# Attention groups processed in reverse order (3, 2, 1, 0), with a rewritten planner that sets the lead of the max work and splits the weighing between the Vector and GpSimd engines by modelled time

A Trainium2 kernel in raw Bass, reviewed for correctness before it was run.

## The reference

~~~python
import numpy as np
import jax
import jax.numpy as jnp
def _softmax(x, axis=-1):
    return jax.nn.softmax(x, axis=axis)
def _gelu(x):
    return jax.nn.gelu(x, approximate=True)
def _silu(x):
    return jax.nn.silu(x)
def _sigmoid(x):
    return jax.nn.sigmoid(x)
def _layernorm(x, axis=-1, eps=1e-05):
    m = jnp.mean(x, axis=axis, keepdims=True)
    v = jnp.var(x, axis=axis, keepdims=True)
    return (x - m) / jnp.sqrt(v + eps)
def _scatter_add(tgt, idx, src, axis=0):
    return tgt.at[idx].add(src)
def _segment_sum(src, seg, n):
    return jax.ops.segment_sum(src, seg, n)
kernel_name = 'mk_prb_d1_jaxref_r8_c27448'
def setup_inputs(seed: int=0):
    np.random.seed(seed)
    _w = jnp.asarray
    def _L0_attn_setup():
        import jax, jax.numpy as jnp
        import numpy as np
        EMBED_DIM = 128
        NUM_HEADS = 16
        HEAD_DIM = EMBED_DIM // NUM_HEADS
        ALPHA = 1.0
        def _power_law_mask(seq_len, dtype):
            pos = jnp.arange(seq_len)
            delta = pos[None, :] - pos[:, None]
            log_d = jnp.log(jnp.maximum(delta, 0).astype(jnp.float32) + 1.0)
            mask = jnp.where(delta > 0, (-ALPHA * log_d).astype(dtype), jnp.zeros((), dtype))
            mask = jnp.where(delta < 0, jnp.asarray(-jnp.inf, dtype), mask)
            return mask
        key = jax.random.key(seed)
        k1, k2, k3 = jax.random.split(key, 3)
        B, S, D = (2, 256, EMBED_DIM)
        hidden_states = jax.random.normal(k1, (B, S, D), dtype=jnp.float32)
        w_attn = jax.random.normal(k2, (D, 3 * D), dtype=jnp.float32) * D ** (-0.5)
        b_attn = jnp.zeros((3 * D,), dtype=jnp.float32)
        w_proj = jax.random.normal(k3, (D, D), dtype=jnp.float32) * D ** (-0.5)
        b_proj = jnp.zeros((D,), dtype=jnp.float32)
        return {'hidden_states': hidden_states, 'w_attn': w_attn, 'b_attn': b_attn, 'w_proj': w_proj, 'b_proj': b_proj}
    _L0_attn_in = _L0_attn_setup()
    def _L0_ffn_setup():
        import jax, jax.numpy as jnp
        import numpy as np
        BLOCK = 16
        _GRID = jnp.array([0.0, 0.5, 1.0, 1.5, 2.0, 3.0, 4.0, 6.0], dtype=jnp.float32)
        _MID = jnp.array([0.25, 0.75, 1.25, 1.75, 2.5, 3.5, 5.0], dtype=jnp.float32)
        def fp4_quant_dequant(x):
            shape = x.shape
            xb = x.reshape(shape[:-1] + (shape[-1] // BLOCK, BLOCK))
            scale = jnp.max(jnp.abs(xb), axis=-1, keepdims=True) / 6.0
            scale = jnp.maximum(scale, jnp.float32(1e-12))
            xn = xb / scale
            idx = jnp.searchsorted(_MID, jnp.abs(xn))
            q = _GRID[idx] * jnp.sign(xn) * scale
            return q.reshape(shape)
        def fp4_linear(x, w):
            xq = fp4_quant_dequant(x)
            wq = fp4_quant_dequant(w)
            return jnp.einsum('bsk,nk->bsn', xq, wq)
        key = jax.random.key(seed)
        k1, k2, k3, k4 = jax.random.split(key, 4)
        H, I = (128, 352)
        x = jax.random.normal(k1, (4, 512, H), dtype=jnp.float32)
        w_gate = jax.random.normal(k2, (I, H), dtype=jnp.float32) * 0.02
        w_up = jax.random.normal(k3, (I, H), dtype=jnp.float32) * 0.02
        w_down = jax.random.normal(k4, (H, I), dtype=jnp.float32) * 0.02
        return {'x': x, 'w_gate': w_gate, 'w_up': w_up, 'w_down': w_down}
    _L0_ffn_in = _L0_ffn_setup()
    _d = {'L0_attn_hidden_states': _L0_attn_in['hidden_states'], 'L0_attn_w_attn': _L0_attn_in['w_attn'], 'L0_attn_b_attn': _L0_attn_in['b_attn'], 'L0_attn_w_proj': _L0_attn_in['w_proj'], 'L0_attn_b_proj': _L0_attn_in['b_proj'], 'L0_ffn_w_gate': _L0_ffn_in['w_gate'], 'L0_ffn_w_up': _L0_ffn_in['w_up'], 'L0_ffn_w_down': _L0_ffn_in['w_down']}
    _x0 = _d['L0_attn_hidden_states']
    _d['L0_attn_hidden_states'] = jax.random.normal(jax.random.fold_in(jax.random.key(seed), 1), (1, 2048, 128), dtype=_x0.dtype)
    del _x0
    return _d
def reference(L0_attn_hidden_states, L0_attn_w_attn, L0_attn_b_attn, L0_attn_w_proj, L0_attn_b_proj, L0_ffn_w_gate, L0_ffn_w_up, L0_ffn_w_down):
    def _L0_attn_ref(hidden_states, w_attn, b_attn, w_proj, b_proj):
        import jax, jax.numpy as jnp
        import numpy as np
        EMBED_DIM = 128
        NUM_HEADS = 16
        HEAD_DIM = EMBED_DIM // NUM_HEADS
        ALPHA = 1.0
        def _power_law_mask(seq_len, dtype):
            pos = jnp.arange(seq_len)
            delta = pos[None, :] - pos[:, None]
            log_d = jnp.log(jnp.maximum(delta, 0).astype(jnp.float32) + 1.0)
            mask = jnp.where(delta > 0, (-ALPHA * log_d).astype(dtype), jnp.zeros((), dtype))
            mask = jnp.where(delta < 0, jnp.asarray(-jnp.inf, dtype), mask)
            return mask
        B, S, D = hidden_states.shape
        H, hd = (NUM_HEADS, HEAD_DIM)
        scaling = hd ** (-0.5)
        qkv = hidden_states @ w_attn + b_attn
        q, k, v = jnp.split(qkv, 3, axis=-1)
        q = q.reshape(B, S, H, hd).transpose(0, 2, 1, 3)
        k = k.reshape(B, S, H, hd).transpose(0, 2, 1, 3)
        v = v.reshape(B, S, H, hd).transpose(0, 2, 1, 3)
        scores = jnp.einsum('bhqd,bhkd->bhqk', q, k) * scaling
        scores = scores + _power_law_mask(S, scores.dtype)[None, None]
        attn = jax.nn.softmax(scores, axis=-1)
        out = jnp.einsum('bhqk,bhkd->bhqd', attn, v)
        out = out.transpose(0, 2, 1, 3).reshape(B, S, D)
        out = out @ w_proj + b_proj
        return out
    def _L0_ffn_ref(x, w_gate, w_up, w_down):
        import jax, jax.numpy as jnp
        import numpy as np
        BLOCK = 16
        _GRID = jnp.array([0.0, 0.5, 1.0, 1.5, 2.0, 3.0, 4.0, 6.0], dtype=jnp.float32)
        _MID = jnp.array([0.25, 0.75, 1.25, 1.75, 2.5, 3.5, 5.0], dtype=jnp.float32)
        def fp4_quant_dequant(x):
            shape = x.shape
            xb = x.reshape(shape[:-1] + (shape[-1] // BLOCK, BLOCK))
            scale = jnp.max(jnp.abs(xb), axis=-1, keepdims=True) / 6.0
            scale = jnp.maximum(scale, jnp.float32(1e-12))
            xn = xb / scale
            idx = jnp.searchsorted(_MID, jnp.abs(xn))
            q = _GRID[idx] * jnp.sign(xn) * scale
            return q.reshape(shape)
        def fp4_linear(x, w):
            xq = fp4_quant_dequant(x)
            wq = fp4_quant_dequant(w)
            return jnp.einsum('bsk,nk->bsn', xq, wq)
        gate = fp4_linear(x, w_gate)
        y = fp4_linear(x, w_up)
        h = jax.nn.silu(gate) * y
        return fp4_linear(h, w_down)
    x = L0_attn_hidden_states
    xn = _layernorm(x, axis=-1)
    x = x + _L0_attn_ref(xn, L0_attn_w_attn, L0_attn_b_attn, L0_attn_w_proj, L0_attn_b_proj) + _L0_ffn_ref(xn, L0_ffn_w_gate, L0_ffn_w_up, L0_ffn_w_down)
    return x
_drawn_inputs = setup_inputs
def setup_inputs(seed=0):
    import zlib
    import numpy as np
    out = dict(_drawn_inputs(seed))
    spreads = {'L0_attn_b_attn': (0.0, 0.1), 'L0_attn_b_proj': (0.0, 0.1)}
    factors = {'L0_ffn_w_gate': 5.728, 'L0_ffn_w_up': 5.454, 'L0_ffn_w_down': 5.471}
    for name, (base, spread) in spreads.items():
        noise = np.random.default_rng([zlib.crc32(name.encode()), seed]).standard_normal(out[name].shape)
        drawn = base * np.exp(spread * noise) if base else spread * noise
        out[name] = jnp.asarray(drawn.astype(out[name].dtype))
    for name, factor in factors.items():
        out[name] = (out[name] * factor).astype(out[name].dtype)
    return out
~~~

## The kernel before

This version passed the check below.

Parts that the change does not touch are left out, as marked.

~~~python
from contextlib import ExitStack
import concourse.bass as bass
from concourse import mybir
F32 = mybir.dt.float32
BF16 = mybir.dt.bfloat16
I32 = mybir.dt.int32
ALU = mybir.AluOpType
ACT = mybir.ActivationFunctionType
AX_X = mybir.AxisListType.X
P = 128
S, D = 2048, 128
NT = S // P
NH = 16
HD = D // NH
SCALE = float(HD) ** -0.5
GQ = 512
NG = S // GQ
TPG = GQ // P
NQ = NH // 4
PARTS = 3
ROWS = PARTS * PARTS * HD
ROWS_PAD = 96
MROW = ROWS_PAD
F = 352
BLK = 16
FCH = [(0, 128), (128, 128), (256, 96)]
XW = S + 6 * P + F
NB = XW // BLK
VC = HD + 1
RING = 5
SB = 3
WORK = 4
OUT_BANK = 7
LAG = 3
NEG = -1e30
EPS = 1e-5
LIST = P * (S // P + 1)
BELOW_TIE = 1.0 - 3 * 2.0 ** -23
EXPONENT = 0x7F800000
ROUND = 1.5 * 2.0 ** 22
LEAD_STEPS = 5
DVE_SHARE = (1, 3)
def on_vector(n):
    num, den = DVE_SHARE
    return (n + 1) * num // den != n * num // den
def plan():
    units = [(g, hq) for g in range(NG) for hq in range(NQ)]
    steps = [(u, b) for u, (g, _) in enumerate(units) for b in reversed(range(TPG * g, NT))]
    maxes = []
    for u, (g, hq) in enumerate(units):
        for a in range(TPG):
            for j in range(4):
                for c in range(g, NG):
                    work = TPG - a if c == g else TPG
                    maxes.append((("max", u, a, j, c), work))
        maxes.append((("rows", u), 0))
    step_work = [4 * min(b - TPG * units[u][0] + 1, TPG) for u, b in steps]
    unit0 = sum(w for (u, b), w in zip(steps, step_work) if u == 0)
    total = sum(w for _, w in maxes)
    lead = unit0 + LEAD_STEPS * 16
    order, done, ahead = [], 0, 0
    i = 0
    while ahead < lead:
        order.append(maxes[i][0])
        ahead += maxes[i][1]
        i += 1
    late = []
    def due(n, *kinds):
        for at, item in list(late):
            if at <= n and item[0] in kinds:
                order.append(item)
                late.remove((at, item))
    for n in range(len(steps) + LAG + 1):
        goal = ahead
        if n < len(steps):
            done += step_work[n]
            goal = min(done + lead, total)
        start = ahead
        def some_maxes(share):
            nonlocal i, ahead
            while i < len(maxes) and (ahead < start + share * (goal - start) or maxes[i][1] == 0):
                order.append(maxes[i][0])
                ahead += maxes[i][1]
                i += 1
        for j in range(4):
            if n < len(steps):
                order.append(("st",) + steps[n] + (j,))
            some_maxes((j + 1) / 5)
            if j == 0:
                due(n, "evac")
            if j == 1 and 1 <= n <= len(steps):
                order.append(("weigh",) + steps[n - 1])
            if j == 2:
                due(n, "close", "turn", "project")
        if LAG <= n < len(steps) + LAG:
            u, b = steps[n - LAG]
            order.append(("pv", u, b))
            if b == TPG * units[u][0]:
                late.append((n + 1, ("evac", u)))
                late.append((n + 1, ("close", u)))
                if units[u][1] == NQ - 1:
                    late.append((n + 2, ("turn", units[u][0])))
                    late.append((n + 3, ("project", units[u][0])))
        some_maxes(1.0)
    order += [item for _, item in late]
    return units, steps, order
def build(nc, x, w_attn, b_attn, w_proj, b_proj, w_gate, w_up, w_down, out):
    units, steps, order = plan()
    max_items = [o for o in order if o[0] == "max"]
    max_no = {o: n for n, o in enumerate(max_items)}
    step_no = {s: n for n, s in enumerate(steps)}
    work_items = [o for o in order if o[0] in ("max", "rows", "close", "turn", "project")]
    work_no = {o: n for n, o in enumerate(work_items)}
    last_max = {u: max(max_no[o] for o in max_items if o[1] == u) for u in range(len(units))}
    pair_vec = [on_vector(n) for n in range(2 * len(steps))]
    def weighed(n, vec):
        return sum(1 for v in pair_vec[:n] if v == vec)
    def parts_of(u):
        g, hq = units[u]
        return g, hq, len(range(g, NG))
    with ExitStack() as ctx:
        def sb(name, shape, dt):
            return ctx.enter_context(nc.sbuf_tensor(name, shape, dt))
        def sem(name):
            return ctx.enter_context(nc.semaphore(name))
        psum = ctx.enter_context(nc.psum_tensor("psum", [P, 8, 512], F32))
        xin = sb("xin", [P, NT, D], F32)
        xw = sb("xw", [P, XW], F32)
        ring = sb("ring", [P, 8, 2, GQ], F32)
        ring_flat = ring[:].rearrange("p a b c -> p (a b c)")
# ... lines 131 to 133 left out
        kop = sb("kop", [P, NH, S], BF16)
        qop = sb("qop", [P, 2, NH, GQ], BF16)
        fbuf = ring_flat[:, 0:6 * F].rearrange("p (s k f) -> p s k f", s=2, k=3)
        dist = sb("dist", [P, S], F32)
# ... lines 138 to 170 left out
        inv_dram = nc.dram_tensor("inv_dram", [P * (S // P + 1)], F32, kind="Internal").ap()
        rows_dram = nc.dram_tensor("rows_dram", [P * LIST], F32, kind="Internal").ap()
        parts_dram = nc.dram_tensor("parts_dram", [2, PARTS, P, S], BF16, kind="Internal").ap()
# ... lines 174 to 230 left out
        att_ready = sem("att_ready")
        attT_psum = sem("attT_psum")
        attT_ready = sem("attT_ready")
        proj_psum = sem("proj_psum")
        fin_ready = sem("fin_ready")
        stored = sem("stored")
        block = ctx.enter_context(nc.Block())
        def work_bank(n):
            return 3 + n % WORK
        def score_bank(e):
            return e % SB
        x_t = x[0].rearrange("(t p) d -> p t d", p=P)
        out_t = out[0].rearrange("(t p) d -> p t d", p=P)
        N_W = 10
        def load_qop(sp, g):
            cols = slice(GQ * g, GQ * (g + 1))
            if g < 2:
                sp.wait_ge(ones_rows, 1)
            sp.wait_ge(parts_stored[0], 16 * (g + 1))
            for i in range(PARTS):
                for j in range(PARTS):
                    r = HD * (PARTS * i + j)
                    sp.dma_start(qop[r:r + HD, g % 2, :, :],
                                 parts_dram[0, i, :, cols].rearrange("(h d) n -> d h n", d=HD)
                                 ).then_inc(qop_loaded[g], 16)
        def slot(k):
            r = k % (2 * RING)
            if r < 8:
                return ring[:, r]
            return xw[:, 2 * GQ * (r - 8):2 * GQ * (r - 7)].rearrange("p (j n) -> p j n", j=2)
        def weigh(eng, ops, u, b, vec, signal):
            g = units[u][0]
            d = b - TPG * g
            n = P * min(d + 1, TPG)
            s = step_no[(u, b)]
            x0 = S - P - P * d
            for pr in range(2):
                k = 2 * s + pr
                if pair_vec[k] != vec:
                    continue
                eng.wait_ge(exp_done, 2 * k + 2)
# ... lines 272 to 275 left out
        def _(sp):
# ... lines 277 to 279 left out
            sp.dma_start(bqk[:], b_attn[0:2 * D].rearrange("(t p) -> p t", p=P),
                         allow_slow_non_contiguous=True).then_inc(w_loaded, 16)
            sp.dma_start(brow[:, 0:D], b_attn[2 * D:3 * D].rearrange("(a n) -> a n", a=1)).then_inc(w_loaded, 16)
            sp.dma_start(brow[:, D:2 * D], b_proj.rearrange("(a n) -> a n", a=1)).then_inc(w_loaded, 16)
            sp.wait_ge(zeroed, 1)
            for m, w in enumerate((w_gate, w_up)):
                o = S + 3 * P * m
                sp.dma_start(xw[:, o:o + 2 * P].rearrange("p (t k) -> p t k", t=2),
                             w[0:2 * P, :].rearrange("(t p) k -> p t k", p=P)).then_inc(w_loaded, 16)
                sp.dma_start(xw[0:F - 2 * P, o + 2 * P:o + 3 * P], w[2 * P:F, :]).then_inc(w_loaded, 16)
            sp.dma_start(xw[:, S + 6 * P:XW], w_down).then_inc(w_loaded, 16)
            sp.dma_start(wp[:], w_proj).then_inc(w_loaded, 16)
            sp.wait_ge(inv_ready, 1)
            sp.dma_start(inv_dram.rearrange("(p n) -> p n", p=P), invd[:]).then_inc(inv_stored, 16)
            sp.wait_ge(inv_stored, 16)
            sp.dma_start(rows_dram.rearrange("(c y) -> c y", c=P),
                         bass.AP(inv_dram.tensor, 0, [[0, P], [1, LIST]])).then_inc(inv_stored, 16)
            sp.wait_ge(inv_stored, 32)
            sp.dma_start(dist[:], bass.AP(rows_dram.tensor, P - 1, [[LIST - 1, P], [1, S]])).then_inc(dist_loaded, 16)
            for c in range(NG):
                cols = slice(GQ * c, GQ * (c + 1))
                for t in range(2):
                    n = 2 * c + t
                    sp.wait_ge(part3_ready, n + 1)
                    sp.dma_start(parts_dram[t, :, :, cols].rearrange("i p n -> p i n"),
                                 qpart[:, t]).then_inc(parts_stored[t], 16)
                sp.wait_ge(parts_stored[1], 16 * (c + 1))
                if c == 0:
                    sp.wait_ge(ones_rows, 1)
                for i in range(PARTS):
                    for j in range(PARTS):
                        r = HD * (PARTS * i + j)
                        sp.dma_start(kop[r:r + HD, :, cols],
                                     parts_dram[1, j, :, cols].rearrange("(h d) n -> d h n", d=HD)
                                     ).then_inc(kop_loaded[c], 16)
                if c == 0:
                    load_qop(sp, 0)
            sp.wait_ge(parts_stored[0], 16 * NG)
            load_qop(sp, 1)
            for o in order:
                if o[0] == "rows":
                    u = o[1]
                    g, hq, _ = parts_of(u)
                    sp.wait_ge(mT_ready, u + 1)
                    for i in range(PARTS):
                        sp.dma_start(qop[MROW + i:MROW + i + 1, g % 2, 4 * hq:4 * hq + 4, :],
                                     mrow[4 * i:4 * i + 4, u % 2, :]).then_inc(mrow_loaded[u % 2], 16)
                if o[0] == "st" and o[3] == 3 and o[2] == TPG * units[o[1]][0] and units[o[1]][1] == NQ - 1:
                    g = units[o[1]][0]
                    if g + 2 < NG:
                        sp.wait_ge(st_psum, 4 * (step_no[(o[1], o[2])] + 1))
                        load_qop(sp, g + 2)
                if o[0] == "project":
                    g = o[1]
                    sp.wait_ge(fin_ready, g + 1)
                    sp.dma_start(out_t[:, TPG * g:TPG * (g + 1), :],
                                 xin[:, TPG * g:TPG * (g + 1), :]).then_inc(stored, 16)
            sp.wait_ge(stored, 16 * NG)
        @block.gpsimd
        def _(pool):
            g_ = nc.gpsimd
            g_.memset(xw[:, S:S + 6 * P], 0.0).then_inc(zeroed, 1)
            g_.memset(ones[:], 1.0).then_inc(pool_seq, 1)
            g_.memset(identf[:], 0.0).then_inc(pool_seq, 1)
            g_.memset(identb[:], 0.0).then_inc(pool_seq, 1)
            g_.memset(tri_q[:], 0.0).then_inc(pool_seq, 1)
            g_.memset(tri_k[:], 0.0).then_inc(pool_seq, 1)
            g_.memset(mxp[:].rearrange("p a b c -> p (a b c)"), NEG).then_inc(pool_seq, 1)
            pool.wait_ge(pool_seq, 6)
            for m in (identf, identb):
                g_.affine_select(out=m[:], in_=m[:], compare_op=ALU.not_equal, fill=1.0, base=0,
                                 pattern=[[-1, P]], channel_multiplier=1).then_inc(consts_ready, 1)
# ... lines 352 to 361 left out
            pool.wait_ge(pool_seq, 7)
            g_.memset(qop[64:P].rearrange("p s a b -> p (s a b)").bitcast(F32), 0.0).then_inc(pool_seq, 1)
            pool.wait_ge(pool_seq, 8)
            g_.memset(kop[MROW:MROW + PARTS].rearrange("p a b -> p (a b)").bitcast(F32),
# ... lines 366 to 374 left out
            g_.tensor_tensor(qv[:, w].rearrange("p (a b) -> p a b", b=BLK), qv[:, w].rearrange("p (a b) -> p a b", b=BLK),
                             sc[:, wb].rearrange("p (a o) -> p a o", o=1).to_broadcast([P, NB - S // BLK, BLK]),
                             ALU.mult).then_inc(wq_ready, 1)
            for t in range(NT):
                s = t % 2
                pool.wait_ge(fround_ready, t + 1)
# ... lines 381 to 388 left out
            pool.wait_ge(dist_loaded, 16)
            for o in order:
                if o[0] == "weigh":
                    weigh(pool, g_, o[1], o[2], False, weighed_pool)
        @block.scalar
        def _(act):
            a_ = nc.scalar
            act.wait_ge(var_ready, 1)
            a_.activation(st1[:, 3], st1[:, 2], ACT.Sqrt).then_inc(std_ready, 1)
            for c in range(NG):
                act.wait_ge(xnT_psum, c + 1)
                a_.activation(xnT[:, GQ * c:GQ * (c + 1)], psum[:, c, :], ACT.Identity).then_inc(xnT_ready, 1)
            act.wait_ge(w_loaded, 16 * N_W)
            for c in range(NG):
                for t in range(2):
                    n = 2 * c + t
                    act.wait_ge(qkv_psum, 3 * c + t + 1)
                    if c >= 1:
                        act.wait_ge(part3_ready, n - 1)
                    a_.activation(qf[:, t], psum[:, 4 + t, :], ACT.Identity, bias=bqk[:, t:t + 1]).then_inc(qk_f32, 1)
                    act.wait_ge(qk_f32, n + 1)
                    if c >= 1:
                        act.wait_ge(parts_stored[t], 16 * c)
                    a_.activation(qpart[:, t, 0], qf[:, t], ACT.Identity).then_inc(part1_ready, 1)
                    act.wait_ge(rest1_ready, n + 1)
                    a_.activation(qpart[:, t, 1], qr[:, t], ACT.Identity).then_inc(part2_ready, 1)
                act.wait_ge(qkv_psum, 3 * c + 3)
                act.wait_ge(consts_ready, 5)
                for a in range(TPG):
                    ins = a_.activation(
                        vaug[:, TPG * c + a, 0:VC * NH].rearrange("p (h e) -> p h e", e=VC)[:, :, 0:HD],
                        psum[:, 6, P * a:P * (a + 1)].rearrange("p (h d) -> p h d", d=HD), ACT.Identity)
                ins.then_inc(v_ready, 1)
            act.wait_ge(wT_psum, 3)
            a_.activation(wgT[:], psum[:, 7, 0:F], ACT.Identity).then_inc(wT_ready, 1)
            a_.activation(wuT[:], psum[:, 4, 0:F], ACT.Identity).then_inc(wT_ready, 1)
            for m, (_, k) in enumerate(FCH):
                ins = a_.activation(wdT[0:k, m], psum[0:k, 5, P * m:P * (m + 1)], ACT.Identity)
                ins.then_inc(wT_ready, 1)
            for c in range(NG):
                act.wait_ge(xqT_psum, c + 1)
                a_.activation(xqT[:, GQ * c:GQ * (c + 1)], psum[:, c, :], ACT.Identity).then_inc(xqT_ready, 1)
            for t in range(NT + 1):
                if t < NT:
                    act.wait_ge(gu_psum, t + 1)
                    if t >= 2:
                        act.wait_ge(hq_ready, t - 1)
                    a_.activation(fbuf[:, t % 2, 0], psum[:, 2 * (t % 2), 0:F], ACT.Sigmoid).then_inc(eg_ready, 1)
                if t >= 1:
                    q = t - 1
                    act.wait_ge(hT_psum, q + 1)
                    if q >= 2:
                        act.wait_ge(down_psum, q - 1)
                    for m, (_, k) in enumerate(FCH):
                        ins = a_.activation(hT[0:k, q % 2, m], psum[0:k, 4 + q % 2, P * m:P * (m + 1)], ACT.Identity)
                    ins.then_inc(hT_ready, 1)
            for o in order:
                if o[0] == "st":
# ... lines 447 to 449 left out
                    e = 4 * s + j
                    act.wait_ge(st_psum, e + 1)
                    if s >= RING:
                        act.wait_ge(pv_done, s - RING + 1)
                    a_.activation(slot(e // 2)[:, j % 2, 0:n], psum[:, score_bank(e), 0:n],
                                  ACT.Exp, scale=SCALE).then_inc(exp_done, 1)
                if o[0] == "rows":
                    u = o[1]
                    act.wait_ge(mT_psum, u + 1)
                    if u >= 2:
                        act.wait_ge(mrow_loaded[u % 2], 16 * PARTS * (u // 2))
                    w = work_no[o]
                    a_.activation(mrow[:, u % 2, :], psum[0:4 * PARTS, work_bank(w), 0:GQ // 2].bitcast(BF16),
                                  ACT.Identity).then_inc(mT_ready, 1)
                if o[0] == "turn":
                    g = o[1]
                    act.wait_ge(attT_psum, g + 1)
                    if g >= 1:
                        act.wait_ge(proj_psum, g)
                    a_.activation(attT, psum[:, work_bank(work_no[o]), :], ACT.Identity).then_inc(attT_ready, 1)
                if o[0] == "evac":
                    u = o[1]
                    act.wait_ge(pv_done, step_no[(u, TPG * units[u][0])] + 1)
                    if u >= 2:
                        act.wait_ge(att_ready, u - 1)
                    a_.activation(osb[:, u % 2], psum[:, OUT_BANK, :], ACT.Identity).then_inc(o_ready, 1)
        @block.vector
        def _(vec):
            v_ = nc.vector
            count = [0]
            def seq(ins):
                count[0] += 1
                ins.then_inc(vec_seq, 1)
                vec.wait_ge(vec_seq, count[0])
            def spread(ap, n, k):
                return ap.rearrange("p (a o) -> p a o", o=1).to_broadcast([P, n, k])
            xn = xw[:, 0:S].rearrange("p (t d) -> p t d", d=D)
            sq = ring_flat[:, S:2 * S].rearrange("p (t d) -> p t d", d=D)
            vec.wait_ge(x_loaded, 16 * NG)
            seq(v_.tensor_reduce(st1[:, 0], xin[:], AX_X, ALU.add))
            seq(v_.tensor_scalar(st1[:, 1], st1[:, 0], 1.0 / D, None, ALU.mult))
# ... lines 491 to 493 left out
            v_.tensor_scalar(st1[:, 2], st1[:, 0], 1.0 / D, EPS, ALU.mult, ALU.add).then_inc(var_ready, 1)
            vec.wait_ge(std_ready, 1)
            seq(v_.reciprocal(st1[:, 4], st1[:, 3]))
            seq(v_.tensor_tensor(st1[:, 4], st1[:, 4], st1[:, 2], ALU.mult))
            seq(v_.tensor_tensor(st1[:, 5], st1[:, 4], st1[:, 3], ALU.add))
            seq(v_.tensor_scalar(st1[:, 4], st1[:, 5], 0.5, None, ALU.mult))
            seq(v_.reciprocal(st1[:, 5], st1[:, 4]))
            v_.tensor_tensor(xn, xn, spread(st1[:, 5], NT, D), ALU.mult).then_inc(xn_ready, 1)
            vec.wait_ge(iota_ready, 1)
            seq(v_.tensor_copy(invd[:], invd[:].bitcast(I32)))
            seq(v_.tensor_scalar(invd[:], invd[:], 1.0, None, ALU.max))
            v_.reciprocal(invd[:], invd[:]).then_inc(inv_ready, 1)
            vec.wait_ge(w_loaded, 16 * N_W)
            vec.wait_ge(xn_ready, 1)
            blocks = xw[:].rearrange("p (a b) -> p a b", b=BLK)
            seq(v_.tensor_reduce(amax[:], blocks, AX_X, ALU.max, apply_absolute_value=True))
# ... lines 510 to 516 left out
            count[0] -= 1
            vec.wait_ge(round_ready, 1)
            xs = slice(0, S)
            seq(v_.tensor_tensor(qv[:, xs], qv[:, xs], qc[:, xs], ALU.add))
# ... lines 521 to 523 left out
            for n in range(2 * NG):
                t = n % 2
                vec.wait_ge(part1_ready, n + 1)
                v_.tensor_tensor(qr[:, t], qf[:, t], qpart[:, t, 0], ALU.subtract).then_inc(rest1_ready, 1)
                vec.wait_ge(part2_ready, n + 1)
                v_.tensor_tensor(qpart[:, t, 2], qr[:, t], qpart[:, t, 1], ALU.subtract).then_inc(part3_ready, 1)
            fb = F // BLK
            for t in range(NT + 2):
                if t < NT:
                    s = t % 2
                    e, h, v = (fbuf[:, s, i] for i in range(3))
                    c = e
                    vec.wait_ge(eg_ready, t + 1)
                    seq(v_.tensor_tensor(h, psum[:, 2 * s, 0:F], e, ALU.mult))
                    count[0] += 1
                    v_.tensor_tensor(h, h, psum[:, 2 * s + 1, 0:F], ALU.mult).then_inc(gu_used, 1)
                    count[0] -= 1
                    vec.wait_ge(gu_used, t + 1)
                    hb = h.rearrange("p (a b) -> p a b", b=BLK)
                    if t >= 2:
                        vec.wait_ge(hT_psum, t - 1)
                    seq(v_.tensor_reduce(famax[:, s], hb, AX_X, ALU.max, apply_absolute_value=True))
                    seq(v_.tensor_scalar(fsc[:, s], famax[:, s], 1.0 / 6.0, 1e-12, ALU.mult, ALU.max))
# ... lines 547 to 551 left out
                if t >= 2:
                    q = t - 2
                    vec.wait_ge(down_psum, q + 1)
                    v_.tensor_tensor(xin[:, q], psum[:, 6 + q % 2, 0:D], xin[:, q], ALU.add).then_inc(down_used, 1)
            vec.wait_ge(dist_loaded, 16)
            for o in order:
                if o[0] == "max":
# ... lines 559 to 561 left out
                    n = GQ - P * a if c == g else GQ
                    vec.wait_ge(scores_psum, m + 1)
                    v_.tensor_reduce(mxp[:, u % 2, 4 * a + j, c - g:c - g + 1], psum[:, work_bank(work_no[o]), 0:n],
                                     AX_X, ALU.max).then_inc(max_used, 1)
                if o[0] == "rows":
                    u = o[1]
                    s = u % 2
                    g, hq, nc_ = parts_of(u)
                    vec.wait_ge(max_used, last_max[u] + 1)
                    flat = mneg[:, s].rearrange("p a j -> p (a j)")
                    seq(v_.tensor_reduce(flat, mxp[:, s, :, 0:nc_], AX_X, ALU.max, negate=True))
                    if u >= 2:
                        vec.wait_ge(mT_psum, u - 1)
                    seq(v_.tensor_copy(mpart[:, s, :, 0], mneg[:, s]))
                    seq(v_.tensor_tensor(mres[:, s, 0], mneg[:, s], mpart[:, s, :, 0], ALU.subtract))
                    seq(v_.tensor_copy(mpart[:, s, :, 1], mres[:, s, 0]))
                    v_.tensor_tensor(mpart[:, s, :, 2], mres[:, s, 0], mpart[:, s, :, 1],
                                     ALU.subtract).then_inc(mparts_ready, 1)
                if o[0] == "weigh":
                    weigh(vec, v_, o[1], o[2], True, weighed_vec)
                if o[0] == "close":
                    u = o[1]
                    g, hq, _ = parts_of(u)
                    vec.wait_ge(oT_psum, u + 1)
                    if g >= 1 and hq == 0:
                        vec.wait_ge(attT_psum, g)
                    o4 = psum[:, work_bank(work_no[o]), :].rearrange("p (t j e) -> p t j e", t=TPG, j=4)
                    if u >= 1:
                        vec.wait_ge(att_ready, u)
                    seq(v_.reciprocal(rz[:], o4[:, :, :, HD]))
                    v_.tensor_tensor(att[:, :, 32 * hq:32 * hq + 32].rearrange("p t (j d) -> p t j d", d=HD),
                                     o4[:, :, :, 0:HD],
                                     rz[:].rearrange("p t (j o) -> p t j o", o=1).to_broadcast([P, TPG, 4, HD]),
                                     ALU.mult).then_inc(att_ready, 1)
                if o[0] == "project":
                    g = o[1]
                    res = xin[:, TPG * g:TPG * (g + 1), :]
                    vec.wait_ge(proj_psum, g + 1)
                    v_.tensor_tensor(res, psum[:, work_bank(work_no[o]), :].rearrange("p (t d) -> p t d", d=D), res,
                                     ALU.add).then_inc(fin_ready, 1)
        @block.tensor
        def _(pe):
            mm = nc.tensor.matmul
            pe.wait_ge(consts_ready, 5)
            pe.wait_ge(xn_ready, 1)
            for t in range(NT):
                ins = nc.tensor.transpose(psum[:, t // TPG, P * (t % TPG):P * (t % TPG + 1)],
                                          xw[:, P * t:P * (t + 1)], identf[:])
                if t % TPG == TPG - 1:
                    ins.then_inc(xnT_psum, 1)
            pe.wait_ge(w_loaded, 16 * N_W)
            for c in range(NG):
                pe.wait_ge(xnT_ready, c + 1)
                for t in range(2):
                    if c >= 1:
                        pe.wait_ge(qk_f32, 2 * (c - 1) + t + 1)
                    mm(psum[:, 4 + t, :], wa[:, D * t:D * (t + 1)], xnT[:, GQ * c:GQ * (c + 1)],
                       start=True, stop=True).then_inc(qkv_psum, 1)
                if c >= 1:
                    pe.wait_ge(v_ready, c)
                for a in range(TPG):
                    o = psum[:, 6, P * a:P * (a + 1)]
                    mm(o, xnT[:, GQ * c + P * a:GQ * c + P * (a + 1)], wa[:, 2 * D:3 * D], start=True, stop=False)
                    ins = mm(o, ones[:], brow[:, 0:D], start=False, stop=True)
                ins.then_inc(qkv_psum, 1)
            pe.wait_ge(wq_ready, 1)
            pe.wait_ge(qk_f32, 2 * NG)
            for m, bank in ((0, 7), (1, 4)):
                for i, (o, k) in enumerate(FCH):
                    c0 = S + 3 * P * m + P * i
                    ins = nc.tensor.transpose(psum[:, bank, o:o + k], qv[0:k, c0:c0 + P], identf[0:k, 0:k])
                ins.then_inc(wT_psum, 1)
            for i, (o, k) in enumerate(FCH):
                c0 = S + 6 * P + o
                ins = nc.tensor.transpose(psum[0:k, 5, P * i:P * (i + 1)], qv[:, c0:c0 + k], identf[:])
            ins.then_inc(wT_psum, 1)
            pe.wait_ge(xq_ready, 1)
            pe.wait_ge(xnT_ready, NG)
            for t in range(NT):
                ins = nc.tensor.transpose(psum[:, t // TPG, P * (t % TPG):P * (t % TPG + 1)],
                                          qv[:, P * t:P * (t + 1)], identf[:])
                if t % TPG == TPG - 1:
                    ins.then_inc(xqT_psum, 1)
            pe.wait_ge(wT_ready, 3)
            pe.wait_ge(xqT_ready, NG)
            def gate_up(t):
                if t >= 2:
                    pe.wait_ge(gu_used, t - 1)
                b = 2 * (t % 2)
                mm(psum[:, b, 0:F], xqT[:, P * t:P * (t + 1)], wgT[:], start=True, stop=True)
                mm(psum[:, b + 1, 0:F], xqT[:, P * t:P * (t + 1)], wuT[:], start=True, stop=True).then_inc(gu_psum, 1)
            def hidden_transposed(t):
                pe.wait_ge(hq_ready, t + 1)
                if t >= 2:
# ... lines 656 to 659 left out
                ins.then_inc(hT_psum, 1)
            def down(t):
                pe.wait_ge(hT_ready, t + 1)
                if t >= 2:
                    pe.wait_ge(down_used, t - 1)
                elif t == 0:
                    pe.wait_ge(v_ready, NG)
                o = psum[:, 6 + t % 2, 0:D]
                for i, (_, k) in enumerate(FCH):
                    mm(o, hT[0:k, t % 2, i], wdT[0:k, i], start=(i == 0), stop=False)
                mm(o, ones[:], brow[:, D:2 * D], start=False, stop=True).then_inc(down_psum, 1)
            gate_up(0)
            gate_up(1)
            for t in range(NT):
# ... lines 674 to 676 left out
                down(t)
            def work_free(n):
                if n < WORK:
                    return
# ... lines 681 to 689 left out
                else:
                    pe.wait_ge(fin_ready, which + 1)
            pe.wait_ge(gu_used, NT)
            pe.wait_ge(hT_ready, NT)
            pe.wait_ge(down_used, NT)
            seen_k = [False] * NG
            seen_q = [False] * NG
            for o in order:
                if o[0] == "max":
                    _, u, a, j, c = o
                    g, hq, _ = parts_of(u)
                    h = 4 * hq + j
                    if not seen_q[g]:
                        seen_q[g] = True
                        pe.wait_ge(qop_loaded[g], 16 * 9)
                    if not seen_k[c]:
                        seen_k[c] = True
                        pe.wait_ge(kop_loaded[c], 16 * 9)
                    w = work_no[o]
                    work_free(w)
                    k0 = P * (TPG * g + a) if c == g else GQ * c
                    n = GQ * (c + 1) - k0
                    ins = mm(psum[:, work_bank(w), 0:n], qop[0:ROWS_PAD, g % 2, h, P * a:P * (a + 1)],
                             kop[0:ROWS_PAD, h, k0:k0 + n], start=True, stop=(c != g))
                    if c == g:
                        ins = mm(psum[:, work_bank(w), 0:P], identb[:], tri_q[:], start=False, stop=True)
                    ins.then_inc(scores_psum, 1)
                if o[0] == "rows":
                    u = o[1]
                    w = work_no[o]
                    work_free(w)
                    pe.wait_ge(mparts_ready, u + 1)
                    rows = psum[0:4 * PARTS, work_bank(w), 0:GQ // 2].bitcast(BF16)
                    for a in range(TPG):
                        ins = nc.tensor.transpose(rows[:, P * a:P * (a + 1)],
                                                  mpart[:, u % 2, a].rearrange("p i j -> p (i j)"), identb[:])
                    ins.then_inc(mT_psum, 1)
                if o[0] == "st":
                    _, u, b, j = o
                    g, hq, _ = parts_of(u)
                    e = 4 * step_no[(u, b)] + j
                    d = b - TPG * g
                    n = P * min(d + 1, TPG)
                    h = 4 * hq + j
                    if b == NT - 1 and j == 0:
                        pe.wait_ge(mrow_loaded[u % 2], 16 * PARTS * (u // 2 + 1))
                    if e >= SB:
                        pe.wait_ge(exp_done, e - SB + 1)
                    ins = mm(psum[:, score_bank(e), 0:n], kop[:, h, P * b:P * (b + 1)],
                             qop[:, g % 2, h, 0:n], start=True, stop=(d >= TPG))
                    if d < TPG:
                        ins = mm(psum[:, score_bank(e), P * d:P * (d + 1)], identb[:], tri_k[:],
                                 start=False, stop=True)
                    ins.then_inc(st_psum, 1)
                if o[0] == "pv":
                    _, u, b = o
                    g, hq, _ = parts_of(u)
                    s = step_no[(u, b)]
                    n = P * min(b - TPG * g + 1, TPG)
                    pe.wait_ge(weighed_vec, weighed(2 * s + 2, True))
                    pe.wait_ge(weighed_pool, weighed(2 * s + 2, False))
                    if b == NT - 1 and u >= 1:
                        pe.wait_ge(o_ready, u)
                    for j in range(4):
                        h = 4 * hq + j
                        ins = mm(psum[32 * j:32 * j + 32, OUT_BANK, 0:n], vaug[:, b, VC * h:VC * h + 32],
                                 slot(2 * s + j // 2)[:, j % 2, 0:n],
                                 start=(b == NT - 1), stop=(b == TPG * g))
                    ins.then_inc(pv_done, 1)
                if o[0] == "close":
# ... lines 760 to 767 left out
                if o[0] == "turn":
# ... lines 769 to 772 left out
                    for a in range(TPG):
                        ins = nc.tensor.transpose(psum[:, bank, P * a:P * (a + 1)], att[:, a], identf[:])
                    ins.then_inc(attT_psum, 1)
                if o[0] == "project":
                    g = o[1]
# ... lines 778 to 780 left out
                    for a in range(TPG):
                        ins = mm(psum[:, bank, P * a:P * (a + 1)], attT[:, P * a:P * (a + 1)], wp[:],
                                 start=True, stop=True)
                    ins.then_inc(proj_psum, 1)
_INS = ['L0_attn_hidden_states', 'L0_attn_w_attn', 'L0_attn_b_attn', 'L0_attn_w_proj', 'L0_attn_b_proj',
        'L0_ffn_w_gate', 'L0_ffn_w_up', 'L0_ffn_w_down']
_OUTS = [((1, S, D), 'float32')]
def kernel(**inputs):
# ... lines 789 to 794 left out
    for name in _INS:
        a = _np.ascontiguousarray(inputs[name])
        arrays[f"in_{name}_dram"] = a
        args.append(nc.dram_tensor(f"in_{name}_dram", a.shape, _mybir.dt.from_np(a.dtype), kind="ExternalInput").ap())
    for i, (shape, dtype) in enumerate(_OUTS):
        dt = _mybir.dt.from_np(_np.dtype(dtype))
        args.append(nc.dram_tensor(f"out_{i}_dram", shape, dt, kind="ExternalOutput").ap())
# ... lines 802 to 806 left out
~~~

## The change

Query group 3 attends only to key chunk 3, so starting with it lets attention begin with only one chunk of `kop` and `qop` loaded, and keeps the longest units for last. The planner now issues maxes up to `FIRST_LEAD + SPEED * done`, so the lead grows with progress. Each weighing pair goes to whichever of Vector and GpSimd a small time model says would finish first. The loops that produce parts, `xnT` and V follow the same group order, and semaphore counts and `qop` slots use the position in the order instead of the group number.

~~~diff
--- before.py
+++ after.py
@@ -37,15 +37,14 @@
 LIST = P * (S // P + 1)
 BELOW_TIE = 1.0 - 3 * 2.0 ** -23
 EXPONENT = 0x7F800000
 ROUND = 1.5 * 2.0 ** 22
-LEAD_STEPS = 5
-DVE_SHARE = (1, 3)
-def on_vector(n):
-    num, den = DVE_SHARE
-    return (n + 1) * num // den != n * num // den
+GROUPS = [3, 2, 1, 0]
+FIRST_LEAD = 40 + 3 * 16
+SLACK = 4000
+SPEED = 1.8
 def plan():
-    units = [(g, hq) for g in range(NG) for hq in range(NQ)]
+    units = [(g, hq) for g in GROUPS for hq in range(NQ)]
     steps = [(u, b) for u, (g, _) in enumerate(units) for b in reversed(range(TPG * g, NT))]
     maxes = []
     for u, (g, hq) in enumerate(units):
         for a in range(TPG):
@@ -54,43 +53,50 @@
                     work = TPG - a if c == g else TPG
                     maxes.append((("max", u, a, j, c), work))
         maxes.append((("rows", u), 0))
     step_work = [4 * min(b - TPG * units[u][0] + 1, TPG) for u, b in steps]
-    unit0 = sum(w for (u, b), w in zip(steps, step_work) if u == 0)
     total = sum(w for _, w in maxes)
-    lead = unit0 + LEAD_STEPS * 16
-    order, done, ahead = [], 0, 0
-    i = 0
-    while ahead < lead:
-        order.append(maxes[i][0])
-        ahead += maxes[i][1]
-        i += 1
+    order, pair_vec = [], []
+    done = ahead = i = 0
+    vec_time = pool_time = 0.0
     late = []
+    def some_maxes(goal):
+        nonlocal i, ahead, vec_time
+        while i < len(maxes) and (ahead < goal or maxes[i][1] == 0):
+            order.append(maxes[i][0])
+            ahead += maxes[i][1]
+            vec_time += 64 + 1.04 * P * maxes[i][1]
+            i += 1
     def due(n, *kinds):
         for at, item in list(late):
             if at <= n and item[0] in kinds:
                 order.append(item)
                 late.remove((at, item))
-    for n in range(len(steps) + LAG + 1):
-        goal = ahead
+    some_maxes(FIRST_LEAD)
+    for n in range(len(steps) + LAG + 4):
         if n < len(steps):
             done += step_work[n]
-            goal = min(done + lead, total)
         start = ahead
-        def some_maxes(share):
-            nonlocal i, ahead
-            while i < len(maxes) and (ahead < start + share * (goal - start) or maxes[i][1] == 0):
-                order.append(maxes[i][0])
-                ahead += maxes[i][1]
-                i += 1
+        goal = min(FIRST_LEAD + SPEED * done, total)
         for j in range(4):
             if n < len(steps):
                 order.append(("st",) + steps[n] + (j,))
-            some_maxes((j + 1) / 5)
+            some_maxes(start + (j + 1) / 5 * (goal - start))
             if j == 0:
                 due(n, "evac")
-            if j == 1 and 1 <= n <= len(steps):
-                order.append(("weigh",) + steps[n - 1])
+            if j == 1:
+                if 1 <= n <= len(steps):
+                    order.append(("weigh",) + steps[n - 1])
+                    size = step_work[n - 1] // 2 * P
+                    for _ in range(2):
+                        vec_end, pool_end = vec_time + 60 + 1.05 * size, pool_time + 2.25 * size
+                        pair_vec.append(vec_end < pool_end)
+                        if vec_end < pool_end:
+                            vec_time = vec_end
+                        else:
+                            pool_time = pool_end
+                    if pool_time < vec_time - SLACK:
+                        pool_time = vec_time - SLACK
             if j == 2:
                 due(n, "close", "turn", "project")
         if LAG <= n < len(steps) + LAG:
             u, b = steps[n - LAG]
@@ -98,22 +104,21 @@
             if b == TPG * units[u][0]:
                 late.append((n + 1, ("evac", u)))
                 late.append((n + 1, ("close", u)))
                 if units[u][1] == NQ - 1:
-                    late.append((n + 2, ("turn", units[u][0])))
-                    late.append((n + 3, ("project", units[u][0])))
-        some_maxes(1.0)
-    order += [item for _, item in late]
-    return units, steps, order
+                    late.append((n + 2, ("turn", u // NQ)))
+                    late.append((n + 3, ("project", u // NQ)))
+        some_maxes(goal)
+    assert not late and i == len(maxes)
+    return units, steps, order, pair_vec
 def build(nc, x, w_attn, b_attn, w_proj, b_proj, w_gate, w_up, w_down, out):
-    units, steps, order = plan()
+    units, steps, order, pair_vec = plan()
     max_items = [o for o in order if o[0] == "max"]
     max_no = {o: n for n, o in enumerate(max_items)}
     step_no = {s: n for n, s in enumerate(steps)}
     work_items = [o for o in order if o[0] in ("max", "rows", "close", "turn", "project")]
     work_no = {o: n for n, o in enumerate(work_items)}
     last_max = {u: max(max_no[o] for o in max_items if o[1] == u) for u in range(len(units))}
-    pair_vec = [on_vector(n) for n in range(2 * len(steps))]
     def weighed(n, vec):
         return sum(1 for v in pair_vec[:n] if v == vec)
     def parts_of(u):
         g, hq = units[u]
@@ -241,17 +246,18 @@
             return e % SB
         x_t = x[0].rearrange("(t p) d -> p t d", p=P)
         out_t = out[0].rearrange("(t p) d -> p t d", p=P)
         N_W = 10
-        def load_qop(sp, g):
+        def load_qop(sp, gi):
+            g = GROUPS[gi]
             cols = slice(GQ * g, GQ * (g + 1))
-            if g < 2:
+            if gi < 2:
                 sp.wait_ge(ones_rows, 1)
-            sp.wait_ge(parts_stored[0], 16 * (g + 1))
+            sp.wait_ge(parts_stored[0], 16 * (gi + 1))
             for i in range(PARTS):
                 for j in range(PARTS):
                     r = HD * (PARTS * i + j)
-                    sp.dma_start(qop[r:r + HD, g % 2, :, :],
+                    sp.dma_start(qop[r:r + HD, gi % 2, :, :],
                                  parts_dram[0, i, :, cols].rearrange("(h d) n -> d h n", d=HD)
                                  ).then_inc(qop_loaded[g], 16)
         def slot(k):
             r = k % (2 * RING)
@@ -295,44 +301,42 @@
             sp.dma_start(rows_dram.rearrange("(c y) -> c y", c=P),
                          bass.AP(inv_dram.tensor, 0, [[0, P], [1, LIST]])).then_inc(inv_stored, 16)
             sp.wait_ge(inv_stored, 32)
             sp.dma_start(dist[:], bass.AP(rows_dram.tensor, P - 1, [[LIST - 1, P], [1, S]])).then_inc(dist_loaded, 16)
-            for c in range(NG):
+            for ci, c in enumerate(GROUPS):
                 cols = slice(GQ * c, GQ * (c + 1))
                 for t in range(2):
-                    n = 2 * c + t
+                    n = 2 * ci + t
                     sp.wait_ge(part3_ready, n + 1)
                     sp.dma_start(parts_dram[t, :, :, cols].rearrange("i p n -> p i n"),
                                  qpart[:, t]).then_inc(parts_stored[t], 16)
-                sp.wait_ge(parts_stored[1], 16 * (c + 1))
-                if c == 0:
+                sp.wait_ge(parts_stored[1], 16 * (ci + 1))
+                if ci == 0:
                     sp.wait_ge(ones_rows, 1)
                 for i in range(PARTS):
                     for j in range(PARTS):
                         r = HD * (PARTS * i + j)
                         sp.dma_start(kop[r:r + HD, :, cols],
                                      parts_dram[1, j, :, cols].rearrange("(h d) n -> d h n", d=HD)
                                      ).then_inc(kop_loaded[c], 16)
-                if c == 0:
-                    load_qop(sp, 0)
-            sp.wait_ge(parts_stored[0], 16 * NG)
-            load_qop(sp, 1)
+                if ci < 2:
+                    load_qop(sp, ci)
             for o in order:
                 if o[0] == "rows":
                     u = o[1]
                     g, hq, _ = parts_of(u)
                     sp.wait_ge(mT_ready, u + 1)
                     for i in range(PARTS):
-                        sp.dma_start(qop[MROW + i:MROW + i + 1, g % 2, 4 * hq:4 * hq + 4, :],
+                        sp.dma_start(qop[MROW + i:MROW + i + 1, u // NQ % 2, 4 * hq:4 * hq + 4, :],
                                      mrow[4 * i:4 * i + 4, u % 2, :]).then_inc(mrow_loaded[u % 2], 16)
                 if o[0] == "st" and o[3] == 3 and o[2] == TPG * units[o[1]][0] and units[o[1]][1] == NQ - 1:
-                    g = units[o[1]][0]
-                    if g + 2 < NG:
+                    gi = o[1] // NQ
+                    if gi + 2 < NG:
                         sp.wait_ge(st_psum, 4 * (step_no[(o[1], o[2])] + 1))
-                        load_qop(sp, g + 2)
+                        load_qop(sp, gi + 2)
                 if o[0] == "project":
-                    g = o[1]
-                    sp.wait_ge(fin_ready, g + 1)
+                    g = GROUPS[o[1]]
+                    sp.wait_ge(fin_ready, o[1] + 1)
                     sp.dma_start(out_t[:, TPG * g:TPG * (g + 1), :],
                                  xin[:, TPG * g:TPG * (g + 1), :]).then_inc(stored, 16)
             sp.wait_ge(stored, 16 * NG)
         @block.gpsimd
@@ -394,26 +398,26 @@
         def _(act):
             a_ = nc.scalar
             act.wait_ge(var_ready, 1)
             a_.activation(st1[:, 3], st1[:, 2], ACT.Sqrt).then_inc(std_ready, 1)
-            for c in range(NG):
-                act.wait_ge(xnT_psum, c + 1)
+            for ci, c in enumerate(GROUPS):
+                act.wait_ge(xnT_psum, ci + 1)
                 a_.activation(xnT[:, GQ * c:GQ * (c + 1)], psum[:, c, :], ACT.Identity).then_inc(xnT_ready, 1)
             act.wait_ge(w_loaded, 16 * N_W)
-            for c in range(NG):
+            for ci, c in enumerate(GROUPS):
                 for t in range(2):
-                    n = 2 * c + t
-                    act.wait_ge(qkv_psum, 3 * c + t + 1)
-                    if c >= 1:
+                    n = 2 * ci + t
+                    act.wait_ge(qkv_psum, 3 * ci + t + 1)
+                    if ci >= 1:
                         act.wait_ge(part3_ready, n - 1)
                     a_.activation(qf[:, t], psum[:, 4 + t, :], ACT.Identity, bias=bqk[:, t:t + 1]).then_inc(qk_f32, 1)
                     act.wait_ge(qk_f32, n + 1)
-                    if c >= 1:
-                        act.wait_ge(parts_stored[t], 16 * c)
+                    if ci >= 1:
+                        act.wait_ge(parts_stored[t], 16 * ci)
                     a_.activation(qpart[:, t, 0], qf[:, t], ACT.Identity).then_inc(part1_ready, 1)
                     act.wait_ge(rest1_ready, n + 1)
                     a_.activation(qpart[:, t, 1], qr[:, t], ACT.Identity).then_inc(part2_ready, 1)
-                act.wait_ge(qkv_psum, 3 * c + 3)
+                act.wait_ge(qkv_psum, 3 * ci + 3)
                 act.wait_ge(consts_ready, 5)
                 for a in range(TPG):
                     ins = a_.activation(
                         vaug[:, TPG * c + a, 0:VC * NH].rearrange("p (h e) -> p h e", e=VC)[:, :, 0:HD],
@@ -582,10 +586,10 @@
                 if o[0] == "close":
                     u = o[1]
                     g, hq, _ = parts_of(u)
                     vec.wait_ge(oT_psum, u + 1)
-                    if g >= 1 and hq == 0:
-                        vec.wait_ge(attT_psum, g)
+                    if u >= NQ and hq == 0:
+                        vec.wait_ge(attT_psum, u // NQ)
                     o4 = psum[:, work_bank(work_no[o]), :].rearrange("p (t j e) -> p t j e", t=TPG, j=4)
                     if u >= 1:
                         vec.wait_ge(att_ready, u)
                     seq(v_.reciprocal(rz[:], o4[:, :, :, HD]))
@@ -593,33 +597,33 @@
                                      o4[:, :, :, 0:HD],
                                      rz[:].rearrange("p t (j o) -> p t j o", o=1).to_broadcast([P, TPG, 4, HD]),
                                      ALU.mult).then_inc(att_ready, 1)
                 if o[0] == "project":
-                    g = o[1]
+                    g = GROUPS[o[1]]
                     res = xin[:, TPG * g:TPG * (g + 1), :]
-                    vec.wait_ge(proj_psum, g + 1)
+                    vec.wait_ge(proj_psum, o[1] + 1)
                     v_.tensor_tensor(res, psum[:, work_bank(work_no[o]), :].rearrange("p (t d) -> p t d", d=D), res,
                                      ALU.add).then_inc(fin_ready, 1)
         @block.tensor
         def _(pe):
             mm = nc.tensor.matmul
             pe.wait_ge(consts_ready, 5)
             pe.wait_ge(xn_ready, 1)
-            for t in range(NT):
-                ins = nc.tensor.transpose(psum[:, t // TPG, P * (t % TPG):P * (t % TPG + 1)],
-                                          xw[:, P * t:P * (t + 1)], identf[:])
-                if t % TPG == TPG - 1:
-                    ins.then_inc(xnT_psum, 1)
+            for c in GROUPS:
+                for t in range(TPG * c, TPG * (c + 1)):
+                    ins = nc.tensor.transpose(psum[:, c, P * (t % TPG):P * (t % TPG + 1)],
+                                              xw[:, P * t:P * (t + 1)], identf[:])
+                ins.then_inc(xnT_psum, 1)
             pe.wait_ge(w_loaded, 16 * N_W)
-            for c in range(NG):
-                pe.wait_ge(xnT_ready, c + 1)
+            for ci, c in enumerate(GROUPS):
+                pe.wait_ge(xnT_ready, ci + 1)
                 for t in range(2):
-                    if c >= 1:
-                        pe.wait_ge(qk_f32, 2 * (c - 1) + t + 1)
+                    if ci >= 1:
+                        pe.wait_ge(qk_f32, 2 * (ci - 1) + t + 1)
                     mm(psum[:, 4 + t, :], wa[:, D * t:D * (t + 1)], xnT[:, GQ * c:GQ * (c + 1)],
                        start=True, stop=True).then_inc(qkv_psum, 1)
-                if c >= 1:
-                    pe.wait_ge(v_ready, c)
+                if ci >= 1:
+                    pe.wait_ge(v_ready, ci)
                 for a in range(TPG):
                     o = psum[:, 6, P * a:P * (a + 1)]
                     mm(o, xnT[:, GQ * c + P * a:GQ * c + P * (a + 1)], wa[:, 2 * D:3 * D], start=True, stop=False)
                     ins = mm(o, ones[:], brow[:, 0:D], start=False, stop=True)
@@ -708,9 +712,9 @@
                     w = work_no[o]
                     work_free(w)
                     k0 = P * (TPG * g + a) if c == g else GQ * c
                     n = GQ * (c + 1) - k0
-                    ins = mm(psum[:, work_bank(w), 0:n], qop[0:ROWS_PAD, g % 2, h, P * a:P * (a + 1)],
+                    ins = mm(psum[:, work_bank(w), 0:n], qop[0:ROWS_PAD, u // NQ % 2, h, P * a:P * (a + 1)],
                              kop[0:ROWS_PAD, h, k0:k0 + n], start=True, stop=(c != g))
                     if c == g:
                         ins = mm(psum[:, work_bank(w), 0:P], identb[:], tri_q[:], start=False, stop=True)
                     ins.then_inc(scores_psum, 1)
@@ -735,9 +739,9 @@
                         pe.wait_ge(mrow_loaded[u % 2], 16 * PARTS * (u // 2 + 1))
                     if e >= SB:
                         pe.wait_ge(exp_done, e - SB + 1)
                     ins = mm(psum[:, score_bank(e), 0:n], kop[:, h, P * b:P * (b + 1)],
-                             qop[:, g % 2, h, 0:n], start=True, stop=(d >= TPG))
+                             qop[:, u // NQ % 2, h, 0:n], start=True, stop=(d >= TPG))
                     if d < TPG:
                         ins = mm(psum[:, score_bank(e), P * d:P * (d + 1)], identb[:], tri_k[:],
                                  start=False, stop=True)
                     ins.then_inc(st_psum, 1)
~~~

## The check

The check is the build for the chip, then a run in the instruction-level simulator with its race detector on. The run must end, and the outputs must be finite and agree with the reference within bounds. The ways it can end:

A. it passes
B. a data race: two accesses to the same memory (SBUF, PSUM or DRAM) that nothing orders, a PSUM bank conflict among them
C. a semaphore race: a wait that different increments can meet, or an increment or clear that is not ordered with a wait and can change what the wait sees
D. deadlock or hang: instructions wait on each other for ever, whether the build finds the cycle, the simulator stops, or the run times out
E. NaN or inf turns up in an output or on the way
F. wrong values: finite, but they differ from the reference by more than the check allows
G. a read of memory that was never written or still holds another tile's data, or an access out of bounds
H. the build refuses the kernel: no space, an operand or instruction that the hardware rules do not allow, or a check of the builder such as low-precision accumulation
I. the chip stops the program with an error

## The review, before the run

**`qop` slots and planner lead (least trusted place).** `load_qop(sp, gi + 2)` refills slot `gi % 2` only after the last `st` of position gi. A max of position gi+2 listed before that `st` would deadlock the TensorE queue.
- Work per unit for g = 3, 2, 1, 0 is 40, 104, 168, 232, for both the `st` and the max lists. Position boundaries are therefore 160, 576, 1248, 2176.
- At the last `st` of position 0, `done` = 160 and the goal is 88 + 288 = 376. Position 2 maxes begin at 576.
- At the last `st` of position 1, `done` = 576 and the goal is 1124.8, while position 3 begins at 1248. One item overshoots by at most 4. Safe, with a margin of about 120.

**The lead must also be large enough.** `rows` of unit u must precede its first `st`, which needs 88 + 0.8·C(u) ≥ W(u).
- u=0: 88 ≥ 40. u=4: 216 ≥ 104. u=8: about 549 ≥ 168. u=12: about 1086 ≥ 232.
- The `maxes[i][1] == 0` clause pulls `rows` in at the boundary.

**Slot parity.** The `load_qop` destination, the `mrow` DMA, the max matmul and the `st` matmul all use the position (`gi % 2` or `u // NQ % 2`). No shown line still uses `g % 2` on `qop`. `qop_loaded[g]` is indexed by group number on both sides and gets 9 × 16 = 144.

**`parts_stored`.** The old `wait_ge(parts_stored[0], 16 * NG)` before `load_qop(1)` is gone.
- Positions 0 and 1 load when exactly one and two q-part stores have been issued, so 16 and 32 are exact.
- Position 2 waits for 48 when 64 may be in flight. ScalarE passed `act.wait_ge(parts_stored[t], 16 * ci)` with ci=3 before the fourth store's data existed, and SP issued that store only after `part3_ready`. The fourth store cannot stand in for the third.
- Position 3 waits for 64.
- Remaining risk: a left-out view, such as `attT`, might overlay `qpart[:, 0]` and have relied on the old wait. Nothing shown says so.

**Early chunk loops.** TensorE, ScalarE and SP all walk `GROUPS`.
- The waits `xnT_psum`, `xnT_ready`, `qkv_psum` 3·ci+t+1, `qk_f32`, `v_ready` and `part3_ready` use ci. Addresses use c.
- The Vector part loop counts n only. `xqT` and the FFN keep natural order, and their waits on the permuted loops' semaphores (`xnT_ready`, `qk_f32`, `v_ready`) are for totals.

**`kop`.** The first max of each chunk waits `kop_loaded[c]` for 144. The `st` of a unit touches only chunks c ≥ g, which its maxes have already waited for. Reading one chunk while another loads was already done by the old max matmuls. `ones_rows` is awaited at ci=0, before any load.

**Max and row buffers.**
- `mxp[u % 2]` is written and read by Vector in order, and every column in `0:nc_` is written.
- `mpart` waits `mT_psum`. `mrow` waits `mrow_loaded` for u−2, so `mrow_loaded` increments from successive units cannot mix.

**Closing work.** `turn` and `project` now carry `u // NQ`.
- `attT_psum`, `proj_psum` and `fin_ready` count in execution order. `close` waits `attT_psum >= u // NQ`, so `att` is not overwritten early.
- `xin` and `out_t` use `GROUPS[o[1]]`. The work-bank release compares `which + 1`, which fits positions.

**End of plan.** The last `pv` is at n = len+2, and its `project` is due at len+5. The range runs to len+6. The goal reaches `total` (2176) once `done` is about 1160, so both asserted conditions hold.

**Weighing split.** `pair_vec` gets two entries for n = 1..len(steps), in step order, which gives 2·160. `weighed` counts those entries against the same list the two engines use. A wait for 0 existed before. Slot reuse still waits `pv_done`: `pv(s-5)` sits at iteration s−2, before `st(s)`.

**Ordering in general.** Every wait inside the main loop names an item earlier in `order`, so no cycle forms (taking in waits on another engine's earlier step of the same item, and on loads issued before the loop). `evac` of u precedes the next unit's first `pv` even for four-step units.

**Numerics and bounds.** The arithmetic is unchanged. The first `pv` of each unit still covers 512 columns with `start=True`.

Chances: A 88%, B 4%, C 2%, D 3%, E 0.5%, F 1.5%, G 0.5%, H 0.4%, I 0.1%.
Forecast: A

## The result

The version passed the check.

## Which parts matter

Each of these was run through the same check:

- the change without its part at lines 410 to 587 (from `if c >= 1:`) of the kernel before: deadlocked ("DeadlockException: Deadlock detected! / simulate(): machine quiescent with 67 timeline(s) still parked — deadlock: /   core 0 I-286: parked on SemWait { wait: SyncWait { sync_type: semaphore, id: 143, ant_name: Some("fround_ready"), wait_mode: sem_ge_imm, wait_value: Some(1), wait_reg: None }, receive_overhead_ns: 35 }")
- the change without its part at lines 597 to 739 (from `g = o[1]`) of the kernel before: read memory that it had not written, or went out of bounds ("RuntimeError: Attempt to read data for psum tensor psum (id: 1) accessed memory that's uninitialized")

## Why

**Counts follow the position; addresses follow the group.** With `GROUPS = [3, 2, 1, 0]`, the first trip has ci = 0 and c = 3. Every cumulative semaphore in the permuted loops over chunks therefore has to be counted with ci. The first shown run breaks this rule; the second leaves one side of such a count walking the old order.

**Run without lines 410 to 587.** This restores three old forms under the new loops: the `parts_stored` guard, `qkv_psum` at `3 * c + 3`, and the `close` guard on g.
- The first one ScalarE reaches is `act.wait_ge(parts_stored[t], 16 * c)`. On its first trip it asks for 48 before any part has been stored.
- That wait stands before the activation that raises `part1_ready`.
- Vector's first wait in its part loop is `part1_ready` ≥ 1, ahead of its `part3_ready` increment.
- SP waits for `part3_ready` ≥ 1 ahead of its first parts store.
- So ScalarE waits for SP, SP for Vector and Vector for ScalarE.

The tool's message shows one wait, on `fround_ready` ≥ 1, and the printed wait on that semaphore is GpSimd's. That is best read as a bystander, because Vector's FFN loop comes after its part loop. The `fround_ready` increment itself is in lines left out.

The other two restored waits would also ask for too much: `qkv_psum` for 12 on the first trip, and `attT_psum` for 3 at the first `close`. Neither was run alone.

**Run without lines 597 to 739.** TensorE then transposes in natural order and raises `xnT_psum` to 1 after bank 0. ScalarE, still walking `GROUPS`, passes `act.wait_ge(xnT_psum, ci + 1)` and reads `psum[:, c, :]` with c = 3. Nothing makes that read wait until bank 3 has been written.

This is ScalarE's first PSUM read, and no earlier PSUM read appears in the printed lines. It fits the tool's "uninitialized" report, which names no bank. The new `for c in GROUPS:` in TensorE makes the nth increment mean the same chunk on both sides.

**`qop` slots.** The loads, the `mrow` DMA, the max matmul and the `st` matmul all use position parity. Group parity here is exactly the opposite (1, 0, 1, 0 against 0, 1, 0, 1). One reader left on `g % 2` would take the other slot. The second run restores that form too, but it stops earlier, so this was not run.

**Slot refill against lead.** `load_qop(sp, gi + 2)` is issued at the last `st` of position gi, so no max of position gi + 2 may precede it.
- Unit work is 40, 104, 168 and 232, so positions start at 0, 160, 576 and 1248.
- `goal = min(FIRST_LEAD + SPEED * done, total)` gives 376 at the end of position 0, below 576.
- It gives 1124.8 at the end of position 1, below 1248.

With `SPEED = 2.1` the second figure would be 1297.6. Maxes of position 3 would then stand in TensorE's queue ahead of the `st` that frees their slot. Not run.

In the other direction, `rows` of a unit must precede its first `st`, which needs 88 + 0.8·C ≥ W. It holds at every position.

**Removed wait.** `sp.wait_ge(parts_stored[0], 16 * NG)` is gone. `load_qop` waits for 16, 32, 48 and 64 by position. At 48 the fourth store cannot stand in for the third, because ScalarE needs `parts_stored[t]` at 48 before it writes the fourth part.

**Weighing split.** The time model may assign pairs either way. `weighed` counts the same `pair_vec` that `weigh` filters on, so the waits before `pv` stay exact: 320 entries for 160 steps.

**Not settled.** Both runs bundle several edits, and each stops at the first break. The planner margins, the `GROUPS[o[1]]` mapping and the `close` guard rest on counting plus the pass. `work_free` and the instructions of `weigh` are partly left out.

## On a chip

The pass does not show that the new split or order is faster. The SBUF page of the Trainium skill says Vector and GpSimd share a port pair under an exclusive lock, so one can block the other outright; the time model in `plan()` gives each engine a fixed rate (1.05 and 2.25 per element) and has no separate term for that lock. No chip run is shown.

## The review in hindsight

The forecast was right. The deciding step was sorting each wait into "uses ci" or "addresses use c" in the early loops, and checking that TensorE, ScalarE and SP all walk `GROUPS`. The two runs fit this: each left out a bundle of conversions and failed, by the trace above at one in those loops.

The review named the planner lead and the `qop` refill as the least trusted place and closed it with numbers: 376 against 576, and 1124.8 against 1248. Neither of the two partial runs tests that place, so it rests on those numbers and the pass. The removed `parts_stored` wait was also worked through correctly, including why a later store cannot satisfy the count of 48.

A mild weakness is that "Every wait inside the main loop names an item earlier in `order`, so no cycle forms" is stated as a summary without walking each kind of item, although the riskiest kinds were worked out above it.

## What to carry to other kernels

When a loop is permuted, split its index in two: the position counts semaphores and picks buffer slots, and the label picks addresses. A label left in a count can ask for a total that no one can yet reach; here the first trip would have waited for 48 and deadlocked. Check also that both sides of a cumulative semaphore walk the same order: with only the consumer permuted, the count was met by the wrong chunk and the read found unwritten PSUM. In a deadlock report, trace back from the named wait, since it may be well downstream of the cycle.
